# Layer norm, learned top-k attention and top-two expert block with shared expert

A Trainium2 kernel in raw Bass, and a series of changes to it. Each change is traced through the code, then its result is given.

Sixteen batches of 256 tokens are normalised twice, projected to query, key and value rows, and scored by a small network on PE, act and dve, which picks the top 25 neighbours of each token. The pool gathers those neighbours' rows from `kv_dram` into `kvg`, and dve weighs and sums them with a softmax that subtracts its maximum. Meanwhile dve routes each token to two experts, and the pool scatters normalised rows to `slot_dram` for the expert matmuls that follow. Most scratch lives in one `arena` whose regions are reused from phase to phase. Every order between engines comes from counted semaphores, such as `route_done`, `staged`, `scattered`, `gathered` and `l2_done`.

## The inputs

The reference program's inputs, by name, type and shape:

~~~text
L0_attn_x: float32 [16, 256, 256]
L0_attn_gamma: float32 [256]
L0_attn_beta: float32 [256]
L0_attn_W1: float32 [128, 256]
L0_attn_b1: float32 [128]
L0_attn_W2: float32 [64, 128]
L0_attn_b2: float32 [64]
L0_attn_W3: float32 [1, 64]
L0_attn_b3: float32 [1]
L0_attn_Wqkv: float32 [192, 256]
L0_attn_bqkv: float32 [192]
L0_attn_Wout: float32 [256, 64]
L0_attn_bout: float32 [256]
L0_ffn_router: float32 [256, 8]
L0_ffn_w_up_gate: float32 [8, 256, 352]
L0_ffn_w_down: float32 [8, 176, 256]
L0_ffn_shared_w_up_gate: float32 [256, 1408]
L0_ffn_shared_w_down: float32 [704, 256]
~~~

## The kernel

This version passes the check below. Parts that the changes do not touch are left out, as marked.

~~~python
import concourse.bass as bass
from concourse import mybir
from contextlib import ExitStack
def lsn_attention_moe_block(
    nc: bass.Bass,
    x_d: bass.AP,
    gamma_d: bass.AP,
    beta_d: bass.AP,
    w1t_d: bass.AP,
    b1_d: bass.AP,
    w2t_d: bass.AP,
    b2_d: bass.AP,
    w3_d: bass.AP,
    b3_d: bass.AP,
    wqkvt_d: bass.AP,
    bqkv_d: bass.AP,
    woutt_d: bass.AP,
    bout_d: bass.AP,
    router_d: bass.AP,
    wug_d: bass.AP,
    wdn_d: bass.AP,
    swug_d: bass.AP,
    swdn_d: bass.AP,
    out_d: bass.AP,
):
# ... lines 26 to 28 left out
    ALU = mybir.AluOpType
    ACT = mybir.ActivationFunctionType
    AX = mybir.AxisListType.X
    ds = bass.ds
    P = 128
    NB, S, D = x_d.shape
    DC = D // P
    NT = NB * S // P
    HALVES = S // P
    F1, G2 = w2t_d.shape
    KD = woutt_d.shape[0]
    HEADS, HD = 32, KD // 32
    TOPK = max(1, int(S * 0.1))
    ROUNDS = (TOPK + 7) // 8
    EPS = 1e-5
    SCALE = float(HD) ** -0.5
    E = router_d.shape[1]
    TOKENS = NB * S
    CAP = -(-TOKENS * 2 * 5 // (E * 4))
    SLOTS = E * CAP
    I = wdn_d.shape[1]
    TAIL = 64
    IM = I - TAIL
    J = swdn_d.shape[0]
    JC = (J - TAIL) // P
    LOWEST = -3.0e38
    UNIT = 4
    STEP_ROWS = 2 * UNIT
    STEPS = P // STEP_ROWS
    BSTEPS = HALVES * STEPS
# ... lines 59 to 61 left out
    NPE = CAP // P
    GPE = NPE // 2
    GB = 2 * GPE
    CT = 4
    NCH = NT // CT
    BEHIND = 3
    XE = 4
    RING = 4
    AHEAD = 2
    x_t = x_d.rearrange("b (h p) d -> p (b h) d", p=P)
    out_t = out_d.rearrange("b (h p) d -> p (b h) d", p=P)
    kv_dram = nc.dram_tensor("kv_rows", (TOKENS, 2 * KD), f32, kind="Internal").ap()
    slot_dram = nc.dram_tensor("slot_inputs", (SLOTS, D), f32, kind="Internal").ap()
    xn_dram = nc.dram_tensor("xn_rows", (P, TOKENS // P, D), f32, kind="Internal").ap()
    yslot_dram = nc.dram_tensor("slot_outputs", (SLOTS, D), f32, kind="Internal").ap()
    ctx = ExitStack()
    with ctx:
        def sb(name, shape, dt=f32):
            return ctx.enter_context(nc.sbuf_tensor(name, shape, dt))
        def sem(name):
            return ctx.enter_context(nc.semaphore(name))
# ... lines 83 to 101 left out
        ARENA = 39584
# ... lines 103 to 111 left out
        def under(n, *dims):
            taken[0] -= n
            return part(n, *dims)
        def part(n, *dims):
            at = taken[0]
            taken[0] = at + n
            assert taken[0] <= ARENA
            view = arena[:, at:at + n]
            if len(dims) == 1:
                return view.rearrange("p (a b) -> p a b", a=dims[0])
            if len(dims) == 2:
                return view.rearrange("p (a b c) -> p a b c", a=dims[0], b=dims[1])
            return view
# ... lines 125 to 142 left out
        KEPT = ARENA - NT * D
# ... lines 144 to 163 left out
        xn2s = part(HALVES * D, HALVES)
        xT1s = part(DC * S, DC)
        xn2T = part(DC * S, DC)
        stats = part(2 * HALVES * 6, 2, HALVES)
        mv = part(2 * HALVES * 2, 2, HALVES)
        veps = part(2 * HALVES, 2)
        rstd = part(2 * HALVES, 2)
        neg_half = part(HALVES)
        assert taken[0] <= attn_base + TOPK * 2 * KD
        taken[0] = attn_base + TOPK * 2 * KD
        logits = part(NT * E, NT)
        best = part(NT * E, NT)
        besti = part(NT * E, NT).bitcast(u32)
        expert = part(NT * 2, NT)
        dlog = part(NT)
        edlog = part(NT)
        eden = part(NT)
        hot = [part(NT * E, NT) for _ in range(2)]
        hots = part(NT * E, NT)
# ... lines 183 to 224 left out
        ps = ctx.enter_context(nc.psum_tensor("ps", [P, 8, 512], f32))
# ... lines 226 to 233 left out
        def ps_l2(n):
            return ps[:, 2 * (n % PS2):2 * (n % PS2) + 2, :]
        ps_hneg = [ps[:, 7, i * S:(i + 1) * S] for i in range(2)]
        ps_sim = ps[:, 6, :].rearrange("p (h n) -> p h n", h=HALVES)
        def ps_xt(g):
            bank = (7, 4)[g] if g < 2 else 6 + g % 2
            return ps[:, bank, :].rearrange("p (c n) -> p c n", c=DC)
        def ps_gate(g):
            return ps[0:IM, 2 * (g % 2), 0:256]
        def ps_up(g):
            return ps[0:IM, 2 * (g % 2) + 1, 0:256]
        def ps_tail(g):
            return ps[:, 2 * (g % 2), 256:512]
        def ps_down(g):
            return ps[:, 4 + g % 2, :].rearrange("p (n d) -> p n d", n=2)
# ... lines 249 to 257 left out
        t2_ready = sem("t2_ready")
        xT1s_ready = sem("xT1s_ready")
        xn2T_ready = sem("xn2T_ready")
        h_ready = sem("h_ready")
        h_saved = sem("h_saved")
        qkv_ready = sem("qkv_ready")
        qkv_saved = sem("qkv_saved")
        kv_stored = sem("kv_stored")
        staged = sem("staged")
        xT1_kept = sem("xT1_kept")
        slots_zeroed = sem("slots_zeroed")
        route_step = sem("route_step")
        hot_ready = sem("hot_ready")
        dlog_ready = sem("dlog_ready")
        exp_routed = sem("exp_routed")
        counts_ready = sem("counts_ready")
        route_done = sem("route_done")
        scattered = sem("scattered")
        r1_dve = sem("r1_dve")
# ... lines 277 to 328 left out
        START = 1
        started = [*ln_step, logits_ready, logits_saved, t1_ready, t2_ready, xT1s_ready, xn2T_ready, h_saved, qkv_ready, qkv_saved, kv_stored,
                   xT1_kept]
        FIRST_CONSTS, LATE_CONSTS = 16 * (5 + 2 * DC), 16 * 7
        LN = [3 * HALVES + 2, 3 * HALVES + 1]
        TS = 3 * ROUNDS - 1
        FOLDS = (12, 6, 3, 2, 1)
        SUBBED, PV_DONE = 4, 5
        AS = PV_DONE + len(FOLDS) + 2
        MADE = 11 + HALVES
        ROWS_AHEAD = 2
        LAG = 3
        GATHER_AT = 9
        PREP = 2 * CT
        SM = JC + 1
        SLOTS_S = NCH * SM
        GROUPS = BSTEPS // 2
        COPY, MOVE = 17, 20
        def dve_rows(s):
            return (6, 7, 6, 3, 3, 7, 5, 4, 5, 2, 7, 6, 2, 2, 3, 6)[s % STEPS]
        passed = {name: sem(f"{name}_passed") for name in ("dve", "pe", "pool")}
        def wait_alone(eng, name, what, value):
            eng.wait_ge(what, value)
            eng.sem_inc(passed[name], 1)
        UG_HIGH = {GPE * e - 3: e for e in range(1, E)}
        UG_LOW = {GPE * e - 2: e for e in range(1, E)}
        DN_HIGH = {GPE * e: e for e in range(1, E)}
        DN_LOW = {GPE * e + 1: e for e in range(1, E)}
        ALL = GB * (E // 2)
        EXP_AT = 0
        SWUG_HIGH, SWUG_LOW = {29: 0, 31: 1}, {32: 0, 34: 1}
        SWDN_HIGH, SWDN_LOW = 34, 37
        EXP_GROUP = {5: NT - 4, 23: NT - 3}
        TOKENS_HIGH, TOKENS_LOW = 36, 38
        EXP_SLOT = {10: NT - 2, 33: NT - 1}
        def expert_gate_up(i):
            return [(wug[i], *(h[:, :, :] for h in wug_r[i]))]
        def expert_down(i):
            return [(wdn[i][rows, m, :], *(h[rows, m, :] for h in wdn_r[i])) for m, rows in enumerate((slice(0, IM), slice(TAIL, 2 * TAIL)))]
        def expert_activations(g):
            return [(rows, sge[g % 3][rows, m, :], *(h[rows, m, :] for h in hTe_r[g % BEHIND]))
                    for m, rows in enumerate((slice(0, IM), slice(TAIL, 2 * TAIL)))]
        def slot_rows(m):
            return slice(0, P) if m < JC else slice(KD, KD + TAIL)
        def ps_heads():
            return ps[0:KD, 3, :]
        def ps_out(n, tiles=1):
            return ps[:, 4 + n:4 + n + tiles, 0:D]
        block = ctx.enter_context(nc.Block())
        @block.sync
        def _(sp):
            def load_x(b):
                sp.dma_start(xn1[:, ds(b * HALVES, HALVES), :], x_t[:, ds(b * HALVES, HALVES), :]).then_inc(x_loaded, 16)
            def load_const(dst, src, done):
                sp.dma_start(dst, src).then_inc(done, 16)
            load_x(0)
            for s in started:
# ... lines 386 to 407 left out
            LOADS = 4
# ... lines 409 to 412 left out
            def store_batch(b):
                sp.dma_start(zv[:, ds(b, 1), :].rearrange("p k n -> p (k n)"), zeros).then_inc(slots_zeroed, 16)
                sp.wait_ge(ln_step[0], START + (b + 1) * LN[0])
                sp.dma_start(xn_dram[:, ds(b * HALVES, HALVES), :], xn1[:, ds(b * HALVES, HALVES), :]).then_inc(xn_spilled, 16)
                sp.wait_ge(qkv_saved, START + b * 2 + 2)
                sp.dma_start(kv_dram[ds(b * S, S), :].rearrange("(h p) n -> p h n", p=P), kvs)\
                  .then_inc(kv_stored, 16)
            with sp.Fori(0, NB - LOADS) as b:
                sp.wait_ge(x_loaded, b * 16 + 16 * LOADS)
                load_x(b + LOADS)
                store_batch(b)
            with sp.Fori(NB - LOADS, NB) as b:
                store_batch(b)
            sp.wait_ge(route_done, 1)
            sp.wait_ge(xn_spilled, 16 * NB)
            def stage(b):
                sp.dma_start(xstage[:, :, :], xn_dram[:, ds(b * HALVES, HALVES), :]).then_inc(staged, 16)
                sp.dma_start(istage[:, :], slot_put[:, ds(b * (HALVES * 2), HALVES * 2)]).then_inc(staged, 16)
            stage(0)
            with sp.Fori(1, NB) as b:
                sp.wait_ge(scattered, b * (16 * 2 * HALVES))
                stage(b)
            sp.wait_ge(batch_copied, NB)
            def expert_rows(dram, g):
                return dram[ds(g // GPE * CAP, CAP), :].rearrange("(p n) d -> p n d", p=P)[:, 2 * (g % GPE):2 * (g % GPE) + 2, :]
            def load_gate_up(e):
                sp.dma_start(wug[e % 2], wug_d[ds(e, 1), :, :].rearrange("o (c p) m -> p (o c) m", p=P)).then_inc(wug_loaded[e % 2], 16)
            def load_down(e):
                raw = wdn[e % 2]
                sp.dma_start(raw[0:IM, 0, :], wdn_d[ds(e, 1), 0:IM, :].rearrange("o p d -> p (o d)"))\
                  .then_inc(wdn_loaded[e % 2], 16)
                sp.dma_start(raw[TAIL:2 * TAIL, 1, :], wdn_d[ds(e, 1), IM:I, :].rearrange("o p d -> p (o d)"))\
                  .then_inc(wdn_loaded[e % 2], 16)
            def load_slots(g):
                sp.dma_start(xe[g % XE], expert_rows(slot_dram, g)).then_inc(xe_loaded[g % XE], 16)
            def store_group(g):
                sp.wait_ge(down_copied, g + 1)
                sp.dma_start(expert_rows(yslot_dram, g), oute[g % 2]).then_inc(y_stored[g % 2], 16)
            for e in range(2):
                load_gate_up(e)
                load_down(e)
            sp.wait_ge(scattered, 16 * 2 * NT)
            for g in range(XE):
                load_slots(g)
            SPLIT = 4
            SWUG_LOAD = 5
            SWDN_LOAD = SWUG_LOAD + 2 * DC * SPLIT
            WIDTH = 2 * J // SPLIT
            def load_shared_gate_up(c, j):
                sp.dma_start(swug[:, c, j * WIDTH:(j + 1) * WIDTH], swug_d[c * P:(c + 1) * P, j * WIDTH:(j + 1) * WIDTH])\
                  .then_inc(swug_loaded, 16)
# ... lines 464 to 510 left out
        def _(pool):
# ... lines 512 to 517 left out
            nc.gpsimd.memset(off_diag[:, :, :], 1.0).then_inc(made, 1)
            pool.wait_ge(made, 7)
            nc.gpsimd.affine_select(out=ident[:, :], in_=ident[:, :], compare_op=ALU.not_equal, fill=1.0, base=0,
                                    pattern=[[-1, P]], channel_multiplier=1).then_inc(made, 1)
            nc.gpsimd.affine_select(out=earlier[:, :], in_=earlier[:, :], compare_op=ALU.is_gt, fill=0.0, base=0,
                                    pattern=[[1, P]], channel_multiplier=-1).then_inc(made, 1)
            nc.gpsimd.iota(iota8[:, :], pattern=[[1, E]], base=0, channel_multiplier=0,
                           allow_small_or_imprecise_dtypes=True).then_inc(made, 1)
            nc.gpsimd.iota(batch_row[:, :], pattern=[[S, NB]], base=0, channel_multiplier=0,
                           allow_small_or_imprecise_dtypes=True).then_inc(made, 1)
            for h in range(HALVES):
                nc.gpsimd.affine_select(out=off_diag[:, h, :], in_=off_diag[:, h, :], compare_op=ALU.not_equal, fill=0.0,
                                        base=P * h, pattern=[[-1, S]], channel_multiplier=1).then_inc(made, 1)
            def inverse_root(b, r):
                pool.wait_ge(ln_step[r], START + b * LN[r] + (2 * HALVES + 1))
                nc.gpsimd.tensor_tensor(rstd[:, r, :], veps[:, r, :], neg_half, ALU.pow).then_inc(rstd_ready[r], 1)
            inverse_root(0, 0)
            with pool.Fori(0, NB - 1) as b:
                inverse_root(b + 1, 0)
                inverse_root(b, 1)
            inverse_root(NB - 1, 1)
            pool.wait_ge(kv_stored, START + 16 * NB)
            pool.wait_ge(slots_zeroed, 16 * NB)
            def pace(b, op):
                if op % EVERY == 0:
                    wait_alone(pool, "pool", l2_done, b * BSTEPS + (BSTEPS + GATHER_AT + op * BSTEPS // ROW))
            def scatter_batch(b, before=None):
                wait_alone(pool, "pool", staged, b * 32 + 32)
                for h in range(HALVES):
                    for k in range(2):
                        if before is not None:
                            pace(before, TOPK + 2 * h + k)
                        pool.indirect_dma_start(
                            out=slot_dram, out_offset=bass.IndirectOffsetOnAxis(ap=istage[:, 2 * h + k:2 * h + k + 1], axis=0),
                            in_=xstage[:, h, :], in_offset=None, bounds_check=SLOTS - 1, oob_is_err=False).then_inc(scattered, 16)
            held = {}
            def hold(what, count):
                if count > held.get(what.name, 0):
                    held[what.name] = count
                    wait_alone(pool, "pool", what, count)
            def gather_turn(t, r):
                if t == NT - 4:
                    return l2_done, NB * BSTEPS - BSTEPS + GATHER_AT + r * (BSTEPS - GATHER_AT) // TOPK
                if t == NT - 1 and r >= IN_GROUPS:
                    return sgu_done, 1 + (r - IN_GROUPS) // 2
                return gu_done, GATHER_GROUP[t] + r * 5 // 8
            def gather_tile(b, h, first, paced, rows=range(TOPK)):
                t = b * HALVES + h
                wait_alone(pool, "pool", idx_ready, t + 1)
                if not first:
                    wait_alone(pool, "pool", attn_step, (t - 2) * AS + PV_DONE)
                for r in rows:
                    if r and r < paced:
                        pace(b, h * (ROW - TOPK) + r)
                    if r >= paced and t >= NT - 4:
                        hold(*gather_turn(t, r))
                    pool.indirect_dma_start(
                        out=kvg[:, h, r, :], out_offset=None, in_=kv_dram,
                        in_offset=bass.IndirectOffsetOnAxis(ap=gidx[:, h, r:r + 1], axis=0)).then_inc(gathered[h], 16)
            def split_expert(parts, loaded, count, done):
                pool.wait_ge(loaded, count)
                for i, (raw, high, low) in enumerate(parts):
                    nc.gpsimd.tensor_copy(high, raw).then_inc(we_high[0], 1)
                    wait_alone(pool, "pool", we_high[0], done + (i + 1))
                    nc.gpsimd.tensor_tensor(low, raw, high.bitcast(f32), ALU.subtract).then_inc(we_low[0], 1)
                    wait_alone(pool, "pool", we_low[0], done + (i + 1))
            def zero_pads():
                pool.wait_ge(l2_done, NB * BSTEPS)
                for high, low in (*wdn_r, *hTe_r):
                    nc.gpsimd.memset(high[0:TAIL, 1, :].bitcast(f32), 0.0).then_inc(pads_zeroed, 1)
                    nc.gpsimd.memset(low[0:TAIL, 1, :].bitcast(f32), 0.0).then_inc(pads_zeroed, 1)
            def add_residual(c):
                pool.wait_ge(resid_loaded, (c + 1) * 32)
                if c >= 2:
                    pool.wait_ge(out_stored[c % 2], c // 2 * 32)
                nc.gpsimd.tensor_tensor(fin[c % 2], resid, xnb, ALU.add).then_inc(resid_ready, 1)
                pool.wait_ge(resid_ready, 2 * c + 1)
                nc.gpsimd.tensor_tensor(fin[c % 2], fin[c % 2], bout[:, :].unsqueeze(1).to_broadcast([P, CT, D]), ALU.add)\
                    .then_inc(resid_ready, 1)
            GATHER_GROUP = {NT - 3: 0, NT - 2: 16, NT - 1: 32}
            IN_GROUPS = 13
            EARLY = 5
            EVERY = 1
            ROW = HALVES * TOPK + 4
            for b in range(EARLY):
                scatter_batch(b)
            for h in range(HALVES):
                gather_tile(0, h, True, TOPK)
            with pool.Fori(1, NB - EARLY + 1) as b:
                gather_tile(b, 0, False, TOPK)
                scatter_batch(b + (EARLY - 1), b)
                gather_tile(b, 1, False, TOPK)
            with pool.Fori(NB - EARLY + 1, NB - 2) as b:
                for h in range(HALVES):
                    gather_tile(b, h, False, TOPK)
            gather_tile(NB - 2, 0, False, 0)
            wait_alone(pool, "pool", gathered[0], (NB - 1) * (16 * TOPK))
            split_expert(expert_gate_up(0), wug_loaded[0], 16, 0)
            split_expert(expert_down(0), wdn_loaded[0], 32, 1)
            zero_pads()
            gather_tile(NB - 2, 1, False, 0)
            gather_tile(NB - 1, 0, False, 0)
            gather_tile(NB - 1, 1, False, 0, range(IN_GROUPS + 7))
            add_residual(0)
            gather_tile(NB - 1, 1, False, 0, range(IN_GROUPS + 7, TOPK))
            def output_turn(c, i):
                if c == 0:
                    return 4 + i * 3 // 4
                return (10, 15, 20, 25, 30, 36, 42)[c - 1] + i * 5 // 8
            def gather_outputs(c):
                if c == 0:
                    pool.wait_ge(down_done, ALL)
                    pool.wait_ge(y_stored[0], 16 * ALL // 2)
                    pool.wait_ge(y_stored[1], 16 * ALL // 2)
                if c >= 2:
                    pool.wait_ge(prep_step, (c - 1) * PREP)
                for n in range(CT):
                    for k in range(2):
# ... lines 636 to 645 left out
        def _(pe):
            pe.wait_ge(made, MADE)
            def transpose_first(b):
                pe.wait_ge(ln_step[0], START + b * LN[0] + (LN[0] - 1))
                pe.wait_ge(xT1_kept, START + b)
                for h in range(HALVES):
                    for c in range(DC):
# ... lines 653 to 662 left out
            def transpose_second(b):
                pe.wait_ge(ln_step[1], START + b * LN[1] + LN[1])
                pe.wait_ge(xn2T_ready, START + b * DC)
                for h in range(HALVES):
                    for c in range(DC):
                        last = nc.tensor.transpose(ps_t2[:, c, h * P:(h + 1) * P], xn2s[:, h, c * P:(c + 1) * P], ident[:, :])
                last.then_inc(t2_ready, 1)
            def project(b):
                pe.wait_ge(xn2T_ready, START + b * DC + DC)
                pe.wait_ge(h_saved, START + b * 2)
                for c in range(DC):
                    last = nc.tensor.matmul(ps_h, w1t[:, c, :], xn2T[:, c, :], start=(c == 0), stop=(c == DC - 1))
                last.then_inc(h_ready, 1)
                pe.wait_ge(qkv_saved, START + b * 2)
                for h in range(HALVES):
                    for c in range(DC):
                        last = nc.tensor.matmul(ps_qkv[:, h, 0:3 * KD], xn2T[:, c, h * P:(h + 1) * P], wqkvt[:, c, :],
                                                start=(c == 0), stop=(c == DC - 1))
                last.then_inc(qkv_ready, 1)
            transpose_first(0)
            pe.wait_ge(first_loaded, FIRST_CONSTS)
            router_logits(0)
            with pe.Fori(0, NB - 1) as b:
                transpose_first(b + 1)
                transpose_second(b)
                router_logits(b + 1)
                project(b)
            transpose_second(NB - 1)
            project(NB - 1)
            pe.wait_ge(xT1_kept, START + NB)
            pe.wait_ge(late_loaded, LATE_CONSTS)
            def count_choices():
                pe.wait_ge(hot_ready, 1)
                hv = hots.rearrange("p t e -> p (t e)")
                nc.tensor.matmul(ps[:, 7, 0:NT * E], earlier[:, :], hv, start=True, stop=True)
                nc.tensor.matmul(ps[:, 7, NT * E:2 * NT * E], ones[:, :], hv, start=True, stop=True).then_inc(counts_ready, 1)
            def layer2(n):
                pe.wait_ge(r1_dve, n + 1)
                pe.wait_ge(r1_act, n + 1)
                if n >= PS2:
                    pe.wait_ge(r2_done, n - PS2 + 1)
                for u in range(2):
                    for v in range(2):
                        last = nc.tensor.matmul(ps_l2(n)[v * G2:(v + 1) * G2, u, :], w2t[:, :],
                                                r1[:, n % R1, 4 * u + 2 * v:4 * u + 2 * v + 2, :], start=True, stop=True)
                last.then_inc(l2_done, 1)
            def layer3(steps, s):
                pe.wait_ge(r2_done, steps)
                for first in range(s, s + L3_STEPS, 2):
                    q = first // 2
                    at = 32 - 2 * q
                    for c in range(4):
                        last = nc.tensor.matmul(ps[32 * c:32 * c + 32, 6, :], w3win[:, at:at + 32],
                                                r2[:, (first + c // 2) % R2, 512 * (c % 2):512 * (c % 2) + 512],
                                                start=(q == 0), stop=(q == GROUPS - 1))
                    last.then_inc(l3_done, 1)
            for n in range(NB * BSTEPS):
                b, s = divmod(n, BSTEPS)
                if n == 1:
                    pe.wait_ge(h_saved, START + 2 * NB)
                    pe.wait_ge(qkv_saved, START + 2 * NB)
                layer2(n)
                if n == 10:
                    count_choices()
                if n == STEPS:
                    pe.wait_ge(route_done, 1)
                if s % L3_STEPS == 1 and n > 1:
                    if s == L3_STEPS + 1 and b:
                        pe.wait_ge(sim_taken, b)
                    layer3(n - 1, (s - 1 - L3_STEPS) % BSTEPS)
            def products(to, weights, moving, first, last_one):
                for i, (a, b) in enumerate(((0, 0), (0, 1), (1, 0))):
                    mm = nc.tensor.matmul(to, weights[a], moving[b], start=(first and i == 0), stop=(last_one and i == 2))
                return mm
            def transpose_slots(g):
                if g == 1:
                    pe.wait_ge(r2_done, NB * BSTEPS - 2)
                if g == 2:
                    pe.wait_ge(sim_taken, NB)
# ... lines 742 to 784 left out
            def transpose_heads(c):
                for n in range(CT):
                    last = nc.tensor.transpose(ps_heads()[:, n * P:(n + 1) * P], qao[:, c * CT + n, :], ident[:, :])
                last.then_inc(aoT_done, 1)
# ... lines 789 to 829 left out
            for q in range(SLOTS_S - BEHIND, SLOTS_S):
                shared_down(q)
        def step_rows(s):
            return [P * (k % 2) + 32 * (2 * (s % 2) + k // UNIT) + 2 * (s // 2) + k // 2 % 2 for k in range(STEP_ROWS)]
        @block.scalar
        def _(act):
            act.wait_ge(made, 5)
            nc.scalar.activation(smax[:, 0:1], ones[:, 0:1], ACT.Copy)
            def keep_first(b):
                act.wait_ge(ln_step[0], START + b * LN[0] + (LN[0] - 1))
                nc.scalar.activation(xn1[:, ds(b * HALVES, HALVES), :], xn1s, ACT.Copy).then_inc(ln_step[0], 1)
                act.wait_ge(t1_ready, START + b + 1)
                act.wait_ge(logits_ready, START + b)
                nc.scalar.activation(xT1s, ps_t1, ACT.Copy).then_inc(xT1s_ready, 1)
                nc.scalar.activation(xT1[:, :, ds(b * S, S)], ps_t1, ACT.Copy).then_inc(xT1_kept, 1)
            def relu1(b, i, s, first):
                n = b * BSTEPS + s
                if n >= R1:
                    act.wait_ge(l2_done, n - R1 + 1)
                if s == 0:
                    act.wait_ge(batch_copied, b + 1)
                    if not first:
                        act.wait_ge(batch_moved, b)
                for k in range(dve_rows(s), STEP_ROWS):
                    at = step_rows(s)[k]
                    last = nc.scalar.activation(r1[:, n % R1, k, :], hneg_now[i] if first else ps_hneg[i], ACT.Relu,
                                                bias=hb_now[i][:, at:at + 1])
                last.then_inc(r1_act, 1)
            def keep_second(b, ahead=0):
                act.wait_ge(t2_ready, START + b + 1)
                act.wait_ge(qkv_ready, START + b)
                for c in range(DC):
                    nc.scalar.activation(xn2T[:, c, :], ps_t2[:, c, :], ACT.Identity, scale=gamma[:, c:c + 1],
                                         bias=beta[:, c:c + 1]).then_inc(xn2T_ready, 1)
                for s in range(ahead):
                    relu1(0, 0, s, True)
                act.wait_ge(h_ready, b + 1)
                nc.scalar.activation(hneg[:, ds(b * S, S)], ps_h, ACT.Copy, scale=-1.0).then_inc(h_saved, 1)
                nc.scalar.activation(hb[:, ds(b * S, S)], ps_h, ACT.Identity, bias=b1[:, 0:1]).then_inc(h_saved, 1)
            keep_first(0)
            act.wait_ge(first_loaded, FIRST_CONSTS)
            with act.Fori(0, NB - 1) as b:
                keep_first(b + 1)
                keep_second(b)
            keep_second(NB - 1, ROWS_AHEAD)
            act.wait_ge(late_loaded, LATE_CONSTS)
            act.wait_ge(qkv_ready, START + NB)
            act.wait_ge(h_saved, START + 2 * NB)
            act.wait_ge(xT1_kept, START + NB)
            def move_next(b, i, first):
                act.wait_ge(batch_copied, b + 2)
                if first:
                    act.wait_ge(route_done, 1)
                nc.scalar.activation(ps_hneg[1 - i], hneg_now[1 - i], ACT.Copy).then_inc(batch_moved, 1)
            def relu2(n):
                act.wait_ge(l2_done, n + 1)
                if n == 0:
                    act.wait_ge(slots_zeroed, 16 * NB)
                    act.wait_ge(kv_stored, START + 16 * NB)
                    act.wait_ge(xn_spilled, 16 * NB)
                if n >= R2:
                    act.wait_ge(l3_done, (n - R2) // 2 + 1)
                nc.scalar.activation(r2[:, n % R2, :].rearrange("p (u n) -> p u n", u=2), ps_l2(n), ACT.Relu, bias=b2[:, 0:1]).then_inc(r2_done, 1)
            def exp_scores(t):
                act.wait_ge(attn_step, t * AS + SUBBED)
                nc.scalar.activation(pve[:, :, KD:KD + HEADS], sc, ACT.Exp, scale=SCALE).then_inc(exp_ready, 1)
# ... lines 896 to 911 left out
            def gate_up_high(e):
                act.wait_ge(wug_loaded[e % 2], (e // 2 + 1) * 16)
                for raw, high, low in expert_gate_up(e % 2):
                    nc.scalar.activation(high, raw, ACT.Copy).then_inc(we_high[e % 2], 1)
            def down_high(e):
                act.wait_ge(wdn_loaded[e % 2], (e // 2 + 1) * 32)
                for raw, high, low in expert_down(e % 2):
                    nc.scalar.activation(high, raw, ACT.Copy).then_inc(we_high[e % 2], 1)
            def shared_gate_up_high(c):
                act.wait_ge(swug_loaded, 128)
                nc.scalar.activation(swug_r[0][:, c, :], swug[:, c, :], ACT.Copy).then_inc(shared_high, 1)
            def shared_down_high():
                act.wait_ge(swdn_loaded, 16 * (JC + 2))
                nc.scalar.activation(swdn_r[0][:, :, :], swdn, ACT.Copy).then_inc(shared_high, 1)
# ... lines 926 to 985 left out
            def slot_high(q):
                rows = slot_rows(q % SM)
                act.wait_ge(smul_done, q + 1)
                nc.scalar.activation(hTs_r[q % RING][0][rows, :], sgs[q % 2][rows], ACT.Copy).then_inc(shigh_done, 1)
            def heads_high(c):
                act.wait_ge(aoT_done, c + 1)
                nc.scalar.activation(hTs_r[(c * SM + JC) % RING][0][0:KD, :], ps_heads(), ACT.Copy).then_inc(aoT_high, 1)
# ... lines 993 to 1009 left out
        def _(dve):
            def tokens(b, h):
                return xn1[:, ds(b * HALVES + h, 1), :].rearrange("p o d -> p (o d)")
# ... lines 1013 to 1032 left out
            def save_logits(b):
                dve.wait_ge(logits_ready, START + b + 1)
                nc.vector.tensor_copy(logits[:, ds(b * HALVES, HALVES), :], ps_logit).then_inc(logits_saved, 1)
# ... lines 1036 to 1043 left out
            def copy_batch(b, i):
                nc.vector.tensor_copy(h_now[i], h_both[:, :, ds(b * S, S)]).then_inc(batch_copied, 1)
            def relu1_begin(n):
                if n >= R1:
                    dve.wait_ge(l2_done, n - R1 + 1)
            def relu1_row(b, i, s, k):
                at = step_rows(s)[k]
                row = nc.vector.tensor_scalar(r1[:, (b * BSTEPS + s) % R1, k, :], hneg_now[i], hb_now[i][:, at:at + 1], 0.0, ALU.add, ALU.max)
                if k == dve_rows(s) - 1:
                    row.then_inc(r1_dve, 1)
# ... lines 1054 to 1081 left out
            def link(ins):
                steps[0] += 1
                ins.then_inc(route_step, 1)
                dve.wait_ge(route_step, steps[0])
            ROUTED = NT // 4
            def route(s):
                if 2 <= s < 6:
                    for t in range((s - 2) * ROUTED, (s - 1) * ROUTED):
                        nc.vector.max(best[:, t, :], logits[:, t, :]).then_inc(route_step, 1)
                        steps[0] += 1
                if s == 6:
# ... lines 1093 to 1099 left out
                if s == 10:
                    dve.wait_ge(route_step, steps[0])
                    link(nc.vector.tensor_copy(expert, besti[:, :, 0:2]))
                    for k in range(2):
                        link(nc.vector.tensor_tensor(hot[k], iota8[:, :].unsqueeze(1).to_broadcast([P, NT, E]),
                                                     expert[:, :, k:k + 1].to_broadcast([P, NT, E]), ALU.is_equal))
                    nc.vector.tensor_tensor(hots, hot[0], hot[1], ALU.add).then_inc(hot_ready, 1)
                w0 = route_w[:, :, 0:1].rearrange("p t o -> p (t o)")
                w1 = route_w[:, :, 1:2].rearrange("p t o -> p (t o)")
# ... lines 1109 to 1129 left out
                    link(nc.vector.tensor_tensor(slot_put[:, :].rearrange("p (t k) -> p t k", k=2), slotf, over, ALU.add))
                    link(nc.vector.tensor_tensor(route_w[:, :, :], route_w[:, :, :], valid, ALU.mult))
                    dve.sem_inc(route_done, 1)
            dve.wait_ge(made, MADE)
            dve.wait_ge(late_loaded, LATE_CONSTS)
            dve.wait_ge(qkv_saved, START + 2 * NB)
            dve.wait_ge(logits_saved, START + NB)
            dve.wait_ge(h_saved, START + 2 * NB)
            dve.wait_ge(xT1_kept, START + NB)
            def zs(h):
                return [z_late if h else z0, z1, z0, z1]
            def take_sims(b):
                dve.wait_ge(l3_done, b * GROUPS + GROUPS)
                nc.vector.scalar_tensor_tensor(z_both, ps_sim, b3[:, 0:1], off_diag[:, :, :], ALU.add, ALU.mult).then_inc(sim_taken, 1)
            def topk_max(t, h, r, b):
                if r == 0:
                    wait_alone(dve, "dve", sim_taken, b + 1)
                else:
                    wait_alone(dve, "dve", topk_step, t * TS + 3 * r)
                nc.vector.max(top8[:, r, :], zs(h)[r]).then_inc(topk_step, 1)
            def topk_find(t, h, r):
                wait_alone(dve, "dve", topk_step, t * TS + (3 * r + 1))
# ... lines 1152 to 1154 left out
            def topk_rows(t, h, b):
                dve.wait_ge(topk_step, t * TS + TS)
                nc.vector.tensor_scalar(gidx[:, h, :], idx8[:, :, :].rearrange("p r k -> p (r k)"), batch_row[:, ds(b, 1)], None, ALU.add)\
                    .then_inc(idx_ready, 1)
            def weigh(t, h, n, first=False):
                if not first:
                    dve.wait_ge(attn_step, t * AS)
                dve.wait_ge(gathered[h], n * (16 * TOPK))
                nc.vector.tensor_tensor(prod, kvg[:, h, :, 0:KD], qao[:, ds(t, 1), :].to_broadcast([P, TOPK, KD]), ALU.mult)\
                    .then_inc(attn_step, 1)
            def add_pairs(t):
                dve.wait_ge(attn_step, t * AS + 1)
                nc.vector.tensor_tensor(sc.rearrange("p r h -> p (r h)"),
                                        prod.rearrange("p r (h d) -> p (r h) d", d=2)[:, :, 0],
                                        prod.rearrange("p r (h d) -> p (r h) d", d=2)[:, :, 1], ALU.add).then_inc(attn_step, 1)
            def find_max(t):
                dve.wait_ge(attn_step, t * AS + 2)
                nc.vector.tensor_reduce(smax[:, :], sc.rearrange("p r h -> p h r"), AX, ALU.max).then_inc(attn_step, 1)
            def less_max(t):
                dve.wait_ge(attn_step, t * AS + 3)
                nc.vector.tensor_tensor(sc, sc, smax[:, :].unsqueeze(1).to_broadcast([P, TOPK, HEADS]), ALU.subtract)\
                    .then_inc(attn_step, 1)
# ... lines 1177 to 1182 left out
            def fold(t, i):
                n = FOLDS[i]
                rows = TOPK - sum(FOLDS[:i])
                dve.wait_ge(attn_step, t * AS + (PV_DONE + i))
                nc.vector.tensor_tensor(pve[:, 0:n, :], pve[:, 0:n, :], pve[:, rows - n:rows, :], ALU.add).then_inc(attn_step, 1)
            def invert(t):
                dve.wait_ge(attn_step, t * AS + (AS - 2))
                nc.vector.reciprocal(srec[:, :], pve[:, 0, KD:KD + HEADS]).then_inc(attn_step, 1)
            def scale(t):
                dve.wait_ge(attn_step, t * AS + (AS - 1))
                nc.vector.tensor_tensor(qao[:, ds(t, 1), :].rearrange("p o (h d) -> p (o h) d", d=2),
                                        pve[:, 0, 0:KD].rearrange("p (h d) -> p h d", d=2),
                                        srec[:, :].unsqueeze(2).to_broadcast([P, HEADS, 2]), ALU.mult).then_inc(attn_step, 1)
            TAKE, TOP = 5, 6
            def pair_batch(b, i, done):
                dve.wait_ge(batch_copied, b + 1)
                for s in range(0 if done else ROWS_AHEAD, BSTEPS):
                    h, s16 = s // STEPS, s % STEPS
                    r = s16 - TOP
                    topk, early, late = done > 0, done == 2 or (done == 1 and h) or (done == 3 and not h), done > 1
                    found, found_b = b * HALVES + (h - 2), b - 1
                    scored, scored_h, scored_n = b * HALVES + (h - 3), 1 - h, b + (h - 1)
                    summed = b * HALVES + (h - 4)
                    if done == 0 and s < STEPS:
                        route(s)
                    relu1_begin(b * BSTEPS + s)
                    for k in range(dve_rows(s)):
                        relu1_row(b, i, s, k)
                        if k == 0:
                            if s == COPY and done < 3:
                                copy_batch(b + 1, 1 - i)
                            if topk and s == TAKE:
                                take_sims(found_b)
                            if topk and 0 <= r < ROUNDS:
                                topk_max(found, h, r, found_b)
                            if topk and r == ROUNDS:
                                topk_rows(found, h, found_b)
                            if late and s16 == 3:
                                times_values(summed, h)
                            if late and s16 == 4:
                                fold(summed, 0)
                            if late and s16 == 10:
                                fold(summed, 1)
                            if late and s16 == 11:
                                fold(summed, 3)
                            if early and s16 == 13:
                                add_pairs(scored)
                            if early and s16 == 14:
                                find_max(scored)
                            if early and s16 == 15:
                                less_max(scored)
                        if k == 1:
                            if early and s16 == 12:
                                weigh(scored, scored_h, scored_n, done == 1)
                        if k == min(2, dve_rows(s) - 1):
                            if topk and 0 <= r < ROUNDS:
                                topk_find(found, h, r)
                            if late and s16 == 10:
                                fold(summed, 2)
                            if late and s16 == 11:
                                fold(summed, 4)
                        if k == min(3, dve_rows(s) - 1):
                            if late and s16 == 11:
                                invert(summed)
                        if k == min(4, dve_rows(s) - 1):
                            if late and s16 == 11:
                                scale(summed)
# ... lines 1250 to 1254 left out
            def split_low(parts, high_done, done, low_done):
                for i, (raw, high, low) in enumerate(parts):
                    dve.wait_ge(high_done, done + (i + 1))
                    nc.vector.tensor_tensor(low, raw, high.bitcast(f32), ALU.subtract).then_inc(low_done, 1)
# ... lines 1259 to 1263 left out
            def slots_low(g):
                dve.wait_ge(xt_high, g + 1)
                x = xTe_r[g % (AHEAD + 1)]
                nc.vector.tensor_tensor(x[1][:, :, :], ps_xt(g), x[0][:, :, :].bitcast(f32), ALU.subtract).then_inc(xt_low, 1)
# ... lines 1268 to 1283 left out
            TOPK_AT = {5: (NT - 2, 0), 12: (NT - 2, 1), 14: (NT - 2, 2), 15: (NT - 2, 3), 22: (NT - 1, 0), 29: (NT - 1, 1), 30: (NT - 1, 2, 3)}
            ATTENTION_AT = {g: (t, i) for t, groups in ((NT - 4, (0, 1, 2, 4, 7, 9, 10, 12)), (NT - 3, (17, 19, 20, 22, 24, 25, 27, 29)))
                            for i, g in enumerate(groups)}
            ATTENTION_SLOT = {q: (t, i) for t, slots in ((NT - 2, (0, 1, 6, 7, 12, 13, 18, 19)), (NT - 1, (24, 25, 30, 31, 36, 37, 42, 43)))
                              for i, q in enumerate(slots)}
            WEIGH_SLOT = {(NCH - 1) * SM + 3: (NCH - 2, (0, 1)), (NCH - 1) * SM + 4: (NCH - 2, (2, 3)), (NCH - 1) * SM + JC: (NCH - 1, (0, 1))}
# ... lines 1290 to 1349 left out
            def heads_low(c):
                high, low = hTs_r[(c * SM + JC) % RING]
                dve.wait_ge(aoT_high, c + 1)
                nc.vector.tensor_tensor(low[0:KD, :], ps_heads(), high[0:KD, :].bitcast(f32), ALU.subtract).then_inc(aoT_low, 1)
# ... lines 1354 to 1365 left out
            def add_down(c, b, done):
                dve.wait_ge(sdown_done, 2 * c + (b + 1))
                nc.vector.tensor_tensor(fin[c % 2][:, 2 * b:2 * b + 2, :], ps_out(2 * b, 2), fin[c % 2][:, 2 * b:2 * b + 2, :], ALU.add)\
                    .then_inc(done, 1)
# ... lines 1370 to 1396 left out
_PRE = "L0_attn_"
_INS = [("L0_attn_x", False), ("L0_attn_gamma", False), ("L0_attn_beta", False), ("L0_attn_W1", True), ("L0_attn_b1", False),
# ... lines 1399 to 1402 left out
_OUTS = [((16, 256, 256), "float32")]
def kernel(**inputs):
# ... lines 1405 to 1410 left out
    for name, transposed in _INS:
# ... lines 1412 to 1420 left out
        args.append(nc.dram_tensor(f"in_{name}_dram", a.shape, _mybir.dt.from_np(a.dtype), kind="ExternalInput").ap())
    for i, (shape, dtype) in enumerate(_OUTS):
        dt = _mybir.dt.from_np(_np.dtype(dtype))
        args.append(nc.dram_tensor(f"out_{i}_dram", shape, dt, kind="ExternalOutput").ap())
# ... lines 1425 to 1429 left out
~~~

## The check

Each version is built for the chip and then run in the instruction-level simulator with its race detector on. The run must end, and the outputs must be finite and agree with the reference within bounds. A version can fail by a data race (a PSUM bank conflict among them), a semaphore race, a deadlock, NaN or inf, wrong values, a read of memory that it has not written, or a refusal by the build. The simulator fills memory that was never written with NaN and refuses most reads of bytes that still belong to an earlier tile.

## Change 1, to the kernel above

~~~diff
--- before.py
+++ after.py
@@ -170,6 +170,14 @@
         rstd = part(2 * HALVES, 2)
         neg_half = part(HALVES)
         assert taken[0] <= attn_base + TOPK * 2 * KD
+        FIRST_PUT = 9
+        early_rows = []
+        taken[0] = attn_base
+        for i in range(FIRST_PUT):
+            if i == TOPK * 2 * KD // (HALVES * D):
+                taken[0] = prod_at
+            early_rows.append(part(HALVES * D, HALVES))
+        assert taken[0] <= prod_at + TOPK * (KD + 2 * HEADS)
         taken[0] = attn_base + TOPK * 2 * KD
         logits = part(NT * E, NT)
         best = part(NT * E, NT)
@@ -425,13 +433,15 @@
                 store_batch(b)
             sp.wait_ge(route_done, 1)
             sp.wait_ge(xn_spilled, 16 * NB)
-            def stage(b):
-                sp.dma_start(xstage[:, :, :], xn_dram[:, ds(b * HALVES, HALVES), :]).then_inc(staged, 16)
-                sp.dma_start(istage[:, :], slot_put[:, ds(b * (HALVES * 2), HALVES * 2)]).then_inc(staged, 16)
+            for i in range(FIRST_PUT):
+                sp.dma_start(early_rows[i], xn_dram[:, i * HALVES:(i + 1) * HALVES, :]).then_inc(staged, 16)
+            def stage(i):
+                sp.dma_start(xstage[:, 0, :], xn_dram[:, ds(i + FIRST_PUT * HALVES, 1), :].rearrange("p o d -> p (o d)")).then_inc(staged, 16)
+                sp.dma_start(istage[:, 0:2], slot_put[:, ds((i + FIRST_PUT * HALVES) * 2, 2)]).then_inc(staged, 16)
             stage(0)
-            with sp.Fori(1, NB) as b:
-                sp.wait_ge(scattered, b * (16 * 2 * HALVES))
-                stage(b)
+            with sp.Fori(1, NT - FIRST_PUT * HALVES) as i:
+                sp.wait_ge(scattered, i * 32 + 16 * 2 * HALVES * FIRST_PUT)
+                stage(i)
             sp.wait_ge(batch_copied, NB)
             def expert_rows(dram, g):
                 return dram[ds(g // GPE * CAP, CAP), :].rearrange("(p n) d -> p n d", p=P)[:, 2 * (g % GPE):2 * (g % GPE) + 2, :]
@@ -541,15 +551,20 @@
             def pace(b, op):
                 if op % EVERY == 0:
                     wait_alone(pool, "pool", l2_done, b * BSTEPS + (BSTEPS + GATHER_AT + op * BSTEPS // ROW))
-            def scatter_batch(b, before=None):
-                wait_alone(pool, "pool", staged, b * 32 + 32)
+            def put(rows, slots):
+                pool.indirect_dma_start(out=slot_dram, out_offset=bass.IndirectOffsetOnAxis(ap=slots, axis=0), in_=rows, in_offset=None,
+                                        bounds_check=SLOTS - 1, oob_is_err=False).then_inc(scattered, 16)
+            def scatter_early(i):
+                wait_alone(pool, "pool", staged, 16 * i + 16)
                 for h in range(HALVES):
                     for k in range(2):
-                        if before is not None:
-                            pace(before, TOPK + 2 * h + k)
-                        pool.indirect_dma_start(
-                            out=slot_dram, out_offset=bass.IndirectOffsetOnAxis(ap=istage[:, 2 * h + k:2 * h + k + 1], axis=0),
-                            in_=xstage[:, h, :], in_offset=None, bounds_check=SLOTS - 1, oob_is_err=False).then_inc(scattered, 16)
+                        n = (i * HALVES + h) * 2 + k
+                        put(early_rows[i][:, h, :], slot_put[:, n:n + 1])
+            def scatter_tile(b):
+                wait_alone(pool, "pool", staged, b * 32 + (16 * FIRST_PUT + 32))
+                for k in range(2):
+                    pace(b, TOPK + k)
+                    put(xstage[:, 0, :], istage[:, k:k + 1])
             held = {}
             def hold(what, count):
                 if count > held.get(what.name, 0):
@@ -596,20 +611,18 @@
                     .then_inc(resid_ready, 1)
             GATHER_GROUP = {NT - 3: 0, NT - 2: 16, NT - 1: 32}
             IN_GROUPS = 13
-            EARLY = 5
             EVERY = 1
-            ROW = HALVES * TOPK + 4
-            for b in range(EARLY):
-                scatter_batch(b)
-            for h in range(HALVES):
-                gather_tile(0, h, True, TOPK)
-            with pool.Fori(1, NB - EARLY + 1) as b:
+            ROW = HALVES * TOPK + 2
+            for i in range(FIRST_PUT):
+                scatter_early(i)
+            wait_alone(pool, "pool", scattered, 16 * 2 * HALVES * FIRST_PUT)
+            gather_tile(0, 0, True, TOPK)
+            scatter_tile(0)
+            gather_tile(0, 1, True, TOPK)
+            with pool.Fori(1, NB - 2) as b:
                 gather_tile(b, 0, False, TOPK)
-                scatter_batch(b + (EARLY - 1), b)
+                scatter_tile(b)
                 gather_tile(b, 1, False, TOPK)
-            with pool.Fori(NB - EARLY + 1, NB - 2) as b:
-                for h in range(HALVES):
-                    gather_tile(b, h, False, TOPK)
             gather_tile(NB - 2, 0, False, 0)
             wait_alone(pool, "pool", gathered[0], (NB - 1) * (16 * TOPK))
             split_expert(expert_gate_up(0), wug_loaded[0], 16, 0)
~~~

The change loads the first FIRST_PUT batches into early_rows, laid over attention buffers, scatters them from there, and stages the remaining rows one tile at a time through xstage and istage. Two things are to be checked: whether the early_rows bytes have no other live use from load to last scatter, and whether staged reaching 16 * i + 16 guarantees that early_rows[i] itself has landed.

`early_rows` is nine blocks of HALVES * D = 512 floats. With TOPK = 25 and KD = 64, six fit in the 3200 floats at `attn_base` and three go to `prod_at`. SP loads them after `route_done`, which dve sends after its waits on `qkv_saved`, `logits_saved` and `h_saved` for all batches, so the layer-norm buffers there are spent. The pool awaits `scattered` at 16 * 2 * HALVES * FIRST_PUT = 576, all 36 puts, before its first gather. The bytes have one use at a time.

SP issues the nine loads back to back, each with `.then_inc(staged, 16)`, and `stage(0)` adds two more DMAs on the same semaphore: eleven in flight, worth 176. `scatter_early(0)` waits for `staged` at 16. The Trainium skill's page "DMA: Bandwidth & Descriptors" states that each participating engine posts its own increment when its share lands, and that completion is not FIFO per issuing engine. A total of 16 can therefore come from shares of several loads, while `early_rows[0]` is incomplete. The first wait on `staged` does not identify its load.

Verdict: it fails with a semaphore race.

Result: the version failed with a semaphore race.

~~~text
SemaphoreRace: Pool (I-585) waits for semaphore $119 staged >= 16, which can be met by SP (I-234) (incremented it to 16) and also by SP (I-240) (incremented it to 112): on hardware the wait may pass after either.
~~~

## Change 2, to the kernel above

~~~diff
--- before.py
+++ after.py
@@ -170,6 +170,14 @@
         rstd = part(2 * HALVES, 2)
         neg_half = part(HALVES)
         assert taken[0] <= attn_base + TOPK * 2 * KD
+        FIRST_PUT = 9
+        early_rows = []
+        taken[0] = attn_base
+        for i in range(FIRST_PUT):
+            if i == TOPK * 2 * KD // (HALVES * D):
+                taken[0] = prod_at
+            early_rows.append(part(HALVES * D, HALVES))
+        assert taken[0] <= prod_at + TOPK * (KD + 2 * HEADS)
         taken[0] = attn_base + TOPK * 2 * KD
         logits = part(NT * E, NT)
         best = part(NT * E, NT)
@@ -264,6 +272,7 @@
         qkv_saved = sem("qkv_saved")
         kv_stored = sem("kv_stored")
         staged = sem("staged")
+        early_staged = [sem(f"early_staged{i}") for i in range(FIRST_PUT)]
         xT1_kept = sem("xT1_kept")
         slots_zeroed = sem("slots_zeroed")
         route_step = sem("route_step")
@@ -339,6 +348,7 @@
         ROWS_AHEAD = 2
         LAG = 3
         GATHER_AT = 9
+        IN_A_ROW = 6
         PREP = 2 * CT
         SM = JC + 1
         SLOTS_S = NCH * SM
@@ -425,13 +435,15 @@
                 store_batch(b)
             sp.wait_ge(route_done, 1)
             sp.wait_ge(xn_spilled, 16 * NB)
-            def stage(b):
-                sp.dma_start(xstage[:, :, :], xn_dram[:, ds(b * HALVES, HALVES), :]).then_inc(staged, 16)
-                sp.dma_start(istage[:, :], slot_put[:, ds(b * (HALVES * 2), HALVES * 2)]).then_inc(staged, 16)
+            for i in range(FIRST_PUT):
+                sp.dma_start(early_rows[i], xn_dram[:, i * HALVES:(i + 1) * HALVES, :]).then_inc(early_staged[i], 16)
+            def stage(i):
+                sp.dma_start(xstage[:, 0, :], xn_dram[:, ds(i + FIRST_PUT * HALVES, 1), :].rearrange("p o d -> p (o d)")).then_inc(staged, 16)
+                sp.dma_start(istage[:, 0:2], slot_put[:, ds((i + FIRST_PUT * HALVES) * 2, 2)]).then_inc(staged, 16)
             stage(0)
-            with sp.Fori(1, NB) as b:
-                sp.wait_ge(scattered, b * (16 * 2 * HALVES))
-                stage(b)
+            with sp.Fori(1, NT - FIRST_PUT * HALVES) as i:
+                sp.wait_ge(scattered, i * 32 + 16 * 2 * HALVES * FIRST_PUT)
+                stage(i)
             sp.wait_ge(batch_copied, NB)
             def expert_rows(dram, g):
                 return dram[ds(g // GPE * CAP, CAP), :].rearrange("(p n) d -> p n d", p=P)[:, 2 * (g % GPE):2 * (g % GPE) + 2, :]
@@ -541,15 +553,22 @@
             def pace(b, op):
                 if op % EVERY == 0:
                     wait_alone(pool, "pool", l2_done, b * BSTEPS + (BSTEPS + GATHER_AT + op * BSTEPS // ROW))
-            def scatter_batch(b, before=None):
-                wait_alone(pool, "pool", staged, b * 32 + 32)
+            def put(rows, slots):
+                pool.indirect_dma_start(out=slot_dram, out_offset=bass.IndirectOffsetOnAxis(ap=slots, axis=0), in_=rows, in_offset=None,
+                                        bounds_check=SLOTS - 1, oob_is_err=False).then_inc(scattered, 16)
+            def scatter_early(i):
+                wait_alone(pool, "pool", early_staged[i], 16)
                 for h in range(HALVES):
                     for k in range(2):
-                        if before is not None:
-                            pace(before, TOPK + 2 * h + k)
-                        pool.indirect_dma_start(
-                            out=slot_dram, out_offset=bass.IndirectOffsetOnAxis(ap=istage[:, 2 * h + k:2 * h + k + 1], axis=0),
-                            in_=xstage[:, h, :], in_offset=None, bounds_check=SLOTS - 1, oob_is_err=False).then_inc(scattered, 16)
+                        n = (i * HALVES + h) * 2 + k
+                        if n and n % IN_A_ROW == 0:
+                            wait_alone(pool, "pool", scattered, 16 * n)
+                        put(early_rows[i][:, h, :], slot_put[:, n:n + 1])
+            def scatter_tile(b):
+                wait_alone(pool, "pool", staged, b * 32 + 32)
+                for k in range(2):
+                    pace(b, TOPK + k)
+                    put(xstage[:, 0, :], istage[:, k:k + 1])
             held = {}
             def hold(what, count):
                 if count > held.get(what.name, 0):
@@ -569,6 +588,8 @@
                 for r in rows:
                     if r and r < paced:
                         pace(b, h * (ROW - TOPK) + r)
+                        if r % IN_A_ROW == 0:
+                            wait_alone(pool, "pool", gathered[h], b * (16 * TOPK) + 16 * r)
                     if r >= paced and t >= NT - 4:
                         hold(*gather_turn(t, r))
                     pool.indirect_dma_start(
@@ -596,20 +617,18 @@
                     .then_inc(resid_ready, 1)
             GATHER_GROUP = {NT - 3: 0, NT - 2: 16, NT - 1: 32}
             IN_GROUPS = 13
-            EARLY = 5
             EVERY = 1
-            ROW = HALVES * TOPK + 4
-            for b in range(EARLY):
-                scatter_batch(b)
-            for h in range(HALVES):
-                gather_tile(0, h, True, TOPK)
-            with pool.Fori(1, NB - EARLY + 1) as b:
+            ROW = HALVES * TOPK + 2
+            for i in range(FIRST_PUT):
+                scatter_early(i)
+            wait_alone(pool, "pool", scattered, 16 * 2 * HALVES * FIRST_PUT)
+            gather_tile(0, 0, True, TOPK)
+            scatter_tile(0)
+            gather_tile(0, 1, True, TOPK)
+            with pool.Fori(1, NB - 2) as b:
                 gather_tile(b, 0, False, TOPK)
-                scatter_batch(b + (EARLY - 1), b)
+                scatter_tile(b)
                 gather_tile(b, 1, False, TOPK)
-            with pool.Fori(NB - EARLY + 1, NB - 2) as b:
-                for h in range(HALVES):
-                    gather_tile(b, h, False, TOPK)
             gather_tile(NB - 2, 0, False, 0)
             wait_alone(pool, "pool", gathered[0], (NB - 1) * (16 * TOPK))
             split_expert(expert_gate_up(0), wug_loaded[0], 16, 0)
~~~

The change stages the first batches in early_rows under early_staged semaphores, stages later rows by tile, and makes the pool wait after every IN_A_ROW early puts and after every IN_A_ROW paced gathers of a tile. Two things are to be checked: whether early_rows shares no bytes with data live between its loads and its last scatter, and whether each awaited count of early_staged, staged, scattered and gathered[h] is reachable and covers the transfers it stands for.

With TOPK = 25, KD = 64 and D = 256, six blocks of 512 floats take 3072 of the 3200 at `attn_base`, and three take 1536 of the 3200 at `prod_at`. SP loads them after `route_done`, which dve sends after its waits on `qkv_saved`, `logits_saved` and `h_saved` for all batches, so the layer-norm buffers there are spent. The pool awaits `scattered` at 576, all 36 puts, before `gather_tile(0, 0, True, TOPK)`, and `weigh` writes `prod` after `gathered[h]`. The blocks share no live bytes.

`early_staged[i]` counts one DMA, so 16 means landed. `stage(i)` adds 32 to `staged`, for i > 0 after `scattered` reaches 576 + 32i, so a single stage is in flight when `scatter_tile(b)` asks for 32b + 32. Tiles 0 to 13 give 576 + 14 * 32 = 1024 = 16 * 2 * NT. The new waits ask `scattered` for 16n after exactly n puts, and `gathered[h]` for 400b + 16r after exactly 25b + r gathers. `pace` asks `l2_done` for at most 488 of 512. Each count is whole and reachable.

Verdict: it passes the check.

Result: the version passed the check.

## Change 3, on top of change 2

~~~diff
--- before.py
+++ after.py
@@ -348,7 +348,6 @@
         ROWS_AHEAD = 2
         LAG = 3
         GATHER_AT = 9
-        IN_A_ROW = 6
         PREP = 2 * CT
         SM = JC + 1
         SLOTS_S = NCH * SM
@@ -561,8 +560,6 @@
                 for h in range(HALVES):
                     for k in range(2):
                         n = (i * HALVES + h) * 2 + k
-                        if n and n % IN_A_ROW == 0:
-                            wait_alone(pool, "pool", scattered, 16 * n)
                         put(early_rows[i][:, h, :], slot_put[:, n:n + 1])
             def scatter_tile(b):
                 wait_alone(pool, "pool", staged, b * 32 + 32)
@@ -588,8 +585,6 @@
                 for r in rows:
                     if r and r < paced:
                         pace(b, h * (ROW - TOPK) + r)
-                        if r % IN_A_ROW == 0:
-                            wait_alone(pool, "pool", gathered[h], b * (16 * TOPK) + 16 * r)
                     if r >= paced and t >= NT - 4:
                         hold(*gather_turn(t, r))
                     pool.indirect_dma_start(
@@ -708,7 +703,8 @@
                 project(b)
             transpose_second(NB - 1)
             project(NB - 1)
-            pe.wait_ge(xT1_kept, START + NB)
+            pe.wait_ge(h_saved, START + 2 * NB)
+            pe.wait_ge(qkv_saved, START + 2 * NB)
             pe.wait_ge(late_loaded, LATE_CONSTS)
             def count_choices():
                 pe.wait_ge(hot_ready, 1)
~~~

The change removes the IN_A_ROW waits and, before layer2, replaces the xT1_kept wait on pe with waits on h_saved and qkv_saved. Two things are to be checked: whether the remaining pool waits suffice for the scatters from early_rows and the gathers into kvg, and whether the new pe waits can be met before any layer2 and cover the PSUM reads that xT1_kept guarded.

Each early put follows `early_staged[i]` at 16, the count of one DMA, and `scattered` at 576 = 36 * 16 is awaited before `gather_tile(0, 0, True, TOPK)`, so no gather overwrites rows still being read. Gathers write distinct `kvg[:, h, r, :]`. A half is refilled after `attn_step` reaches (t - 2) * AS + PV_DONE, and `weigh` awaits `gathered[h]` at n * 400, full tiles only. The dropped waits ordered nothing else.

PE's new waits ask for START + 2 * NB = 33. Act's last `keep_second` supplies the final `h_saved` after `h_ready`, which `project(NB - 1)` raised earlier on PE. Its ahead steps, n = 0 and 1, are the first slots of the `r1` ring; `relu1` awaits `l2_done` only from n >= R1. `qkv_saved` follows the same `project`. Neither needs `layer2`.

`xT1_kept` marked act's read of `ps_t1`. The last such read, in `keep_first(NB - 1)`, precedes the final `hb` activation on act, whose queue the Trainium skill's page "PSUM — Partial Sum Buffer" calls strict FIFO. `h_saved` at 33 thus covers it, and also the reads of `ps_h`.

Verdict: it passes the check.

Result: the version passed the check.
